# A change to a kernel

A Trainium2 kernel in raw Bass. Each change is traced through the code before it is run; then its result is given, and at the end why.

## The inputs

From the reference program:

~~~python
kernel_name = 'mk_dlrm_tower_d1_rec_r8_325c94'
~~~

The reference program's inputs, by name, type and shape:

~~~text
dense_ctx: float32 [2048, 16]
ids: int32 [2048, 40]
tbl_0: float32 [12500, 64]
tbl_1: float32 [1250, 64]
tbl_2: float32 [1250, 64]
tbl_3: float32 [125000, 64]
tbl_4: float32 [1250, 64]
tbl_5: float32 [12500, 64]
tbl_6: float32 [125000, 64]
tbl_7: float32 [1000, 64]
tbl_8: float32 [1000, 64]
tbl_9: float32 [125000, 64]
tbl_10: float32 [12500, 64]
tbl_11: float32 [1250, 64]
tbl_12: float32 [12500, 64]
tbl_13: float32 [1250, 64]
tbl_14: float32 [1000, 64]
tbl_15: float32 [1250, 64]
tbl_16: float32 [1250, 64]
tbl_17: float32 [1250, 64]
tbl_18: float32 [1250, 64]
tbl_19: float32 [1250, 64]
tbl_20: float32 [1000, 64]
tbl_21: float32 [1000, 64]
tbl_22: float32 [1250, 64]
tbl_23: float32 [1000, 64]
tbl_24: float32 [1250, 64]
tbl_25: float32 [12500, 64]
tbl_26: float32 [12500, 64]
tbl_27: float32 [1250, 64]
tbl_28: float32 [1250, 64]
tbl_29: float32 [12500, 64]
tbl_30: float32 [1250, 64]
tbl_31: float32 [1000, 64]
tbl_32: float32 [1000, 64]
tbl_33: float32 [1000, 64]
tbl_34: float32 [1000, 64]
tbl_35: float32 [1250, 64]
tbl_36: float32 [1250, 64]
tbl_37: float32 [1000, 64]
tbl_38: float32 [1000, 64]
tbl_39: float32 [1250, 64]
W_top1: float32 [796, 512]
b_top1: float32 [512]
W_top2: float32 [512, 256]
b_top2: float32 [256]
W_top3: float32 [256, 1]
L0_rec_W: float32 [780, 64, 64]
~~~

## The kernel

This version passes the check below.

~~~python
import concourse.bass as bass
import concourse.mybir as mybir
import numpy as np
from contextlib import ExitStack
B, F, D, DENSE = 2048, 40, 64, 16
N1, N2 = 512, 256
P128 = 128
GROUPS = 4
GB = B // GROUPS
TILES = GB // P128
PAIRS = F // 2
def unit_list():
    out = []
    for k in reversed(range(PAIRS)):
        out += [(k, jp) for jp in range(PAIRS - 1, k, -1)]
        if k % 2 == 0:
            out.append((k, k))
    return out
UNITS = unit_list()
NU = len(UNITS)
QUADS = NU // 2
ZT = 7
FIRST_QUADS = QUADS - 32 * (ZT // 2)
DENSE_ROW = 16
W_COLS = 2 * D
W_UNITS, W_SLOTS = 10, 3
W_LOADS = NU // W_UNITS
START = {}
for _n, (_k, _jp) in enumerate(UNITS):
    START.setdefault(_k, _n)
START[PAIRS - 1] = 0
def z_part(q):
    return (0, q) if q < FIRST_QUADS else (1 + (q - FIRST_QUADS) // 32, (q - FIRST_QUADS) % 32)
def part_end(p):
    return FIRST_QUADS + 32 * p
def z_place(block, half):
    part, at = z_part(block // 4)
    if part == 0:
        return 32 * (block % 4) + 2 * at + half, 0
    return 32 * (block % 4) + at, 2 * part - 1 + half
def unit_pairs(n):
    k, jp = UNITS[n]
    if k == jp:
        return [(0, 1, 2 * k, 2 * k + 1, False), (1, 0, 2 * k + 2, 2 * k + 3, True)]
    return [(b, h, 2 * k + b, 2 * jp + h, False) for b in range(2) for h in range(2)]
def z_slot(g, t):
    return ZT if t == 0 and g % 2 else t
U_SLOTS, P_SLOTS, STAGE_SLOTS = 3, 12, 6
BATCH = 2
RAMP_UNITS, UNITS_PER_PAIR, PAIR_LEAD = 130, 10, 14.5
RUN_PAIRS = 4
MLP_STEPS = N1 // P128 + N2 // P128 + 1
TOTAL = GROUPS * NU
def tr_at(m):
    g, r = divmod(m, PAIRS)
    if g == 0:
        first = START[PAIRS - 1 - r]
        return first - 0.5 + 0.01 * r if r < 9 else min(first - 4.5, 10.2 * r - 48)
    return RAMP_UNITS + UNITS_PER_PAIR * (m - PAIRS) + PAIR_LEAD + 0.3
def red_at(q):
    batch = 2 * q // BATCH
    return min((batch + 3) * BATCH - 0.5 + 0.0001 * (q % BATCH), TOTAL - 0.4 + 0.0001 * q)
def mlp_at(g, m):
    at = red_at((g + 1) * QUADS - 1)
    if g == GROUPS - 1:
        return at + 0.01 * (m + 1)
    return at + (m + 1) * BATCH + 0.1 + (BATCH if m >= 4 else 0) + (BATCH if m == 6 else 0)
def pe_order():
    steps = [(tr_at(m), ("tr", *divmod(m, PAIRS))) for m in range(GROUPS * PAIRS)]
    steps += [(n, ("main", *divmod(n, NU))) for n in range(TOTAL)]
    steps += [(red_at(q), ("red", *divmod(q, QUADS))) for q in range(GROUPS * QUADS)]
    steps += [(mlp_at(g, m), ("mlp", g, m)) for g in range(GROUPS) for m in range(MLP_STEPS)]
    return [s for _, s in sorted(steps, key=lambda x: x[0])]
PE_STEPS = pe_order()
U_USES = [s for s in PE_STEPS if s[0] != "red"]
U_AT = {s: k for k, s in enumerate(U_USES)}
STEP_US = {"main": 0.855, "red": 0.86, "tr": 0.68, "mlp": 4.7}
GATHER_GAP = 1.7
def gather_marks():
    ends, at, count = [], 0.0, {"main": 0, "red": 0, "tr": 0, "mlp": 0}
    for kind, *_ in PE_STEPS:
        at += STEP_US[kind]
        count[kind] += 1
        ends.append((at, kind, count[kind]))
    unit_end = {c: t for t, kind, c in ends if kind == "main"}
    marks, k = [], 0
    for m in range(PAIRS, GROUPS * PAIRS):
        due = unit_end[int(RAMP_UNITS + UNITS_PER_PAIR * (m - PAIRS))]
        for _ in range(2 * TILES):
            while ends[k][0] < due or ends[k][1] == "tr":
                k += 1
            marks.append(ends[k][1:])
            due = ends[k][0] + GATHER_GAP
    return marks
GATHER_MARKS = gather_marks()
ZP = 1 + ZT // 2
def act_order():
    steps = [(tr_at(m) + 0.001, ("v", *divmod(m, PAIRS))) for m in range(GROUPS * PAIRS)]
    steps += [(red_at(g * QUADS + part_end(p) - 1) + 0.001, ("z", g, p)) for g in range(GROUPS) for p in range(ZP)]
    steps += [(mlp_at(g, m) + 0.001, ("mlp", g, m)) for g in range(GROUPS) for m in range(MLP_STEPS)]
    return [s for _, s in sorted(steps, key=lambda x: x[0])]
def build(nc, ids, tables, dense_t, w_units, w1, b1, w2, b2, w3, y):
    fp32, i32 = mybir.dt.float32, mybir.dt.int32
    ALU = mybir.AluOpType
    ACT = mybir.ActivationFunctionType
    ctx = ExitStack()
    with ctx:
        def sb(name, shape, dt=fp32):
            return ctx.enter_context(nc.sbuf_tensor(name, shape, dt))
        def sem(name):
            return ctx.enter_context(nc.semaphore(name))
        V = sb("V", [P128, 2, PAIRS, GB])
        wf = sb("wf", [P128, W_SLOTS, W_UNITS * W_COLS])
        P = sb("P", [P128, P_SLOTS, 2, GB])
        z = sb("z", [P128, ZT + 1, GB])
        w1s = sb("w1s", [P128, ZT, N1])
        w2s = sb("w2s", [P128, N1 // P128, N2])
        w3s = sb("w3s", [P128, N2 // P128])
        b1s = sb("b1s", [P128, N1 // P128])
        b2s = sb("b2s", [P128, N2 // P128])
        h1 = sb("h1", [P128, N1 // P128, GB])
        h2 = sb("h2", [P128, N2 // P128, GB])
        ys = sb("ys", [P128, GB])
        stage = sb("stage", [P128, STAGE_SLOTS, TILES, P128])
        idx = sb("idx", [P128, GROUPS * TILES, F], i32)
        ident = sb("ident", [P128, P128])
        sel = sb("sel", [P128, 62])
        half = sb("half", [P128, 63])
        Ups = ctx.enter_context(nc.psum_tensor("Ups", [P128, U_SLOTS, 2, GB], fp32))
        Zps = ctx.enter_context(nc.psum_tensor("Zps", [P128, 2, GB], fp32))
        idx_loaded = sem("idx_loaded")
        rested = sem("rested")
        consts_loaded = sem("consts_loaded")
        ident_zeroed = sem("ident_zeroed")
        ident_ready = sem("ident_ready")
        sel_zeroed = sem("sel_zeroed")
        sel_ready = sem("sel_ready")
        gathered = [sem(f"gathered{n}") for n in range(STAGE_SLOTS)]
        wf_loaded = [sem(f"wf_loaded{n}") for n in range(W_SLOTS)]
        dense_loaded = sem("dense_loaded")
        tr_done = sem("tr_done")
        main_done = sem("main_done")
        red_done = sem("red_done")
        mlp_done = sem("mlp_done")
        mul_done = sem("mul_done")
        v_done = sem("v_done")
        z_done = sem("z_done")
        mlp_out = sem("mlp_out")
        y_written = sem("y_written")
        rest = ys[32:64, :]
        block = ctx.enter_context(nc.Block())
        def wait(eng, s, value):
            if value > 0:
                eng.wait_ge(s, value)
        @block.sync
        def _(sp):
            sp.dma_start(idx[:, :, :], ids).then_inc(idx_loaded, 16)
            for c in range(GROUPS * W_LOADS):
                if c == W_SLOTS:
                    for dst, src in (
                        (w1s[:, :, :], w1),
                        (w2s[:, :, :], w2.rearrange("(k p) n -> p k n", p=P128)),
                        (w3s[:, :], w3),
                        (b1s[:, :], b1),
                        (b2s[:, :], b2),
                    ):
                        sp.dma_start(dst, src).then_inc(consts_loaded, 16)
                wait(sp, main_done, (c - W_SLOTS + 1) * W_UNITS)
                x = c % W_LOADS
                sp.dma_start(wf[:, c % W_SLOTS, :], w_units[:, x * W_UNITS * W_COLS:(x + 1) * W_UNITS * W_COLS]
                             ).then_inc(wf_loaded[c % W_SLOTS], 16)
            sp.wait_ge(y_written, 16 * GROUPS)
        @block.gpsimd
        def _(pool):
            pool.memset(ident[:, :], 0.0).then_inc(ident_zeroed, 1)
            pool.wait_ge(ident_zeroed, 1)
            pool.affine_select(out=ident[:, :], in_=ident[:, :], compare_op=ALU.not_equal, fill=1.0, base=0,
                               pattern=[[-1, P128]], channel_multiplier=1).then_inc(ident_ready, 1)
            pool.wait_ge(idx_loaded, 16)
            pool.wait_ge(ident_ready, 1)
            rests = 0
            for m in range(GROUPS * PAIRS):
                g, r = divmod(m, PAIRS)
                wait(pool, tr_done, m - STAGE_SLOTS + 1)
                for t in range(TILES):
                    for f in range(2):
                        if m >= PAIRS:
                            kind, count = GATHER_MARKS[2 * TILES * (m - PAIRS) + 2 * t + f]
                            pool.wait_ge({"main": main_done, "red": red_done, "mlp": mlp_done}[kind], count)
                        field = 2 * (PAIRS - 1 - r) + f
                        pool.indirect_dma_start(
                            out=stage[:, m % STAGE_SLOTS, t, D * f:D * f + D], out_offset=None, in_=tables[field][:, :],
                            in_offset=bass.IndirectOffsetOnAxis(ap=idx[:, g * TILES + t, field:field + 1], axis=0),
                        ).then_inc(gathered[m % STAGE_SLOTS], 16)
                        if RUN_PAIRS <= m < PAIRS or (t, f) == (TILES - 1, 1):
                            rests += 1
                            pool.memset(rest, 0.0).then_inc(rested, 1)
                            pool.wait_ge(rested, rests)
        @block.scalar
        def _(act):
            for kind, g, x in act_order():
                if kind == "v":
                    m = g * PAIRS + x
                    slot = U_AT[("tr", g, x)] % U_SLOTS
                    act.wait_ge(tr_done, m + 1)
                    wait(act, mul_done, (g - 1) * NU)
                    act.copy(V[:, g % 2, PAIRS - 1 - x, :], Ups[:, slot, 0, :]).then_inc(v_done, 1)
                elif kind == "z":
                    act.wait_ge(red_done, g * QUADS + part_end(x))
                    if g and x:
                        act.wait_ge(mlp_done, (g - 1) * MLP_STEPS + 4)
                    if g > 1 and not x:
                        act.wait_ge(mlp_done, (g - 2) * MLP_STEPS + 4)
                    if x:
                        act.copy(z[:, 2 * x - 1:2 * x + 1, :], Zps[:, :, :]).then_inc(z_done, 1)
                    else:
                        act.copy(z[:, z_slot(g, 0), :], Zps[:, 0, :]).then_inc(z_done, 1)
                        act.wait_ge(z_done, g * ZP + 1)
                        act.dma_start(z[DENSE_ROW:DENSE_ROW + DENSE, z_slot(g, 0), :],
                                      dense_t[:, g * GB:(g + 1) * GB]).then_inc(dense_loaded, 16)
                else:
                    slot = U_AT[("mlp", g, x)] % U_SLOTS
                    if g == 0 and x == 0:
                        act.wait_ge(consts_loaded, 16 * 5)
                    act.wait_ge(mlp_done, g * MLP_STEPS + x + 1)
                    if x < 4:
                        act.activation(h1[:, x, :], Ups[:, slot, 0, :], ACT.Relu, bias=b1s[:, x:x + 1]
                                       ).then_inc(mlp_out, 1)
                    elif x < 6:
                        act.activation(h2[:, x - 4, :], Ups[:, slot, 0, :], ACT.Relu, bias=b2s[:, x - 4:x - 3]
                                       ).then_inc(mlp_out, 1)
                    else:
                        wait(act, y_written, 16 * g)
                        act.copy(ys[0:1, :], Ups[0:1, slot, 0, :]).then_inc(mlp_out, 1)
                        act.wait_ge(mlp_out, (g + 1) * MLP_STEPS)
                        act.dma_start(y[g * GB:(g + 1) * GB, :].rearrange("n o -> o n"), ys[0:1, :]
                                      ).then_inc(y_written, 16)
        @block.vector
        def _(dve):
            dve.memset(sel[:, :], 0.0).then_inc(sel_zeroed, 1)
            dve.wait_ge(sel_zeroed, 1)
            dve.memset(sel[0:D, 30:31], 1.0).then_inc(sel_ready, 1)
            dve.memset(sel[D:P128, 31:32], 1.0).then_inc(sel_ready, 1)
            dve.memset(half[:, :], 0.0).then_inc(sel_zeroed, 1)
            dve.wait_ge(sel_zeroed, 2)
            dve.memset(half[:, 31:32], 1.0).then_inc(sel_ready, 1)
            for n in range(TOTAL):
                g, x = divmod(n, NU)
                k, jp = UNITS[x]
                slot = U_AT[("main", g, x)] % U_SLOTS
                if k == jp:
                    v = V[:, g % 2, k:k + 2, :]
                else:
                    v = V[:, g % 2, jp:jp + 1, :].to_broadcast([P128, 2, GB])
                dve.wait_ge(main_done, n + 1)
                wait(dve, red_done, (n - P_SLOTS) // 2 + 1)
                dve.tensor_tensor(P[:, n % P_SLOTS, :, :], Ups[:, slot, :, :], v, ALU.mult).then_inc(mul_done, 1)
        @block.tensor
        def _(pe):
            pe.wait_ge(ident_ready, 1)
            pe.wait_ge(sel_ready, 3)
            def wait_slot(step):
                k = U_AT[step] - U_SLOTS
                if k < 0:
                    return
                kind, g, x = U_USES[k]
                if kind == "main":
                    pe.wait_ge(mul_done, g * NU + x + 1)
                elif kind == "tr":
                    pe.wait_ge(v_done, g * PAIRS + x + 1)
                else:
                    pe.wait_ge(mlp_out, g * MLP_STEPS + x + 1)
            for step in PE_STEPS:
                kind, g, x = step
                if kind != "red":
                    wait_slot(step)
                    slot = U_AT[step] % U_SLOTS
                if kind == "tr":
                    m = g * PAIRS + x
                    pe.wait_ge(gathered[m % STAGE_SLOTS], 16 * 2 * TILES * (m // STAGE_SLOTS + 1))
                    for t in range(TILES):
                        last = pe.transpose(Ups[:, slot, 0, P128 * t:P128 * (t + 1)], stage[:, m % STAGE_SLOTS, t, :],
                                            ident[:, :])
                    last.then_inc(tr_done, 1)
                elif kind == "main":
                    n = g * NU + x
                    k, jp = UNITS[x]
                    c, u = divmod(n, W_UNITS)
                    if u == 0:
                        pe.wait_ge(wf_loaded[c % W_SLOTS], 16 * (c // W_SLOTS + 1))
                    pe.wait_ge(v_done, g * PAIRS + PAIRS - k)
                    for strip in range(4):
                        for b in range(2):
                            rows, out = slice(D * b, D * b + D), slice(32 * strip, 32 * strip + 32)
                            pair = k + 1 if b and k == jp else k
                            at = u * W_COLS + 32 * strip
                            last = pe.matmul(Ups[out, slot, b, :], wf[rows, c % W_SLOTS, at:at + 32],
                                             V[rows, g % 2, pair, :], start=True, stop=True)
                    last.then_inc(main_done, 1)
                elif kind == "red":
                    part, at = z_part(x)
                    pe.wait_ge(mul_done, g * NU + 2 * x + 2)
                    if at == 0:
                        wait(pe, z_done, g * ZP + part)
                    for strip in range(4):
                        n = g * NU + 2 * x + strip // 2
                        out = slice(32 * strip, 32 * strip + 32)
                        start, stop = at == 0, x + 1 == part_end(part)
                        if part == 0:
                            last = pe.matmul(Zps[out, 0, :], sel[:, 30 - 2 * at:62 - 2 * at],
                                             P[:, n % P_SLOTS, strip % 2, :], start=start, stop=stop)
                            continue
                        for h in range(2):
                            rows = slice(D * h, D * h + D)
                            last = pe.matmul(Zps[out, h, :], half[rows, 31 - at:63 - at],
                                             P[rows, n % P_SLOTS, strip % 2, :], start=start, stop=stop)
                    last.then_inc(red_done, 1)
                elif x < 4:
                    if x == 0:
                        pe.wait_ge(consts_loaded, 16 * 5)
                        pe.wait_ge(dense_loaded, 16 * (g + 1))
                    for k in range(ZT):
                        if x == 0 and k in (0, ZT - 2):
                            pe.wait_ge(z_done, g * ZP + (ZP if k else ZP - 1))
                        last = pe.matmul(Ups[:, slot, 0, :], w1s[:, k, P128 * x:P128 * (x + 1)], z[:, z_slot(g, k), :],
                                         start=k == 0, stop=k == ZT - 1)
                    last.then_inc(mlp_done, 1)
                elif x < 6:
                    for k in range(4):
                        if x == 4:
                            pe.wait_ge(mlp_out, g * MLP_STEPS + k + 1)
                        last = pe.matmul(Ups[:, slot, 0, :], w2s[:, k, P128 * (x - 4):P128 * (x - 3)], h1[:, k, :],
                                         start=k == 0, stop=k == 3)
                    last.then_inc(mlp_done, 1)
                else:
                    for k in range(2):
                        pe.wait_ge(mlp_out, g * MLP_STEPS + 5 + k)
                        last = pe.matmul(Ups[0:1, slot, 0, :], w3s[:, k:k + 1], h2[:, k, :], start=k == 0, stop=k == 1)
                    last.then_inc(mlp_done, 1)
def kernel(**inputs):
    import concourse.bacc as bacc
    from concourse.bass_utils import run_bass_kernel_spmd
    W = np.asarray(inputs["L0_rec_W"])
    W1 = np.asarray(inputs["W_top1"])
    first = {}
    for i in range(F):
        first[i] = sum(F - 1 - a for a in range(i))
    wu = np.zeros((2, D, NU, 2, D), W.dtype)
    w1 = np.zeros((P128, ZT, N1), W1.dtype)
    for n in range(NU):
        for block, half, i, j, turned in unit_pairs(n):
            pair = first[i] + j - i - 1
            wu[block, :, n, half, :] = W[pair].T if turned else W[pair]
            row, tile = z_place(2 * n + block, half)
            w1[row, tile] = W1[pair]
    pairs = F * (F - 1) // 2
    w1[DENSE_ROW:DENSE_ROW + DENSE, 0] = W1[pairs:]
    arrays = {
        "ids": np.ascontiguousarray(np.asarray(inputs["ids"]).reshape(B // P128, P128, F).transpose(1, 0, 2)),
        "dense_t": np.ascontiguousarray(np.asarray(inputs["dense_ctx"]).T),
        "w_units": wu.reshape(P128, NU * W_COLS),
        "w1": w1,
        "b1": np.ascontiguousarray(np.asarray(inputs["b_top1"]).reshape(-1, P128).T),
        "w2": np.ascontiguousarray(inputs["W_top2"]),
        "b2": np.ascontiguousarray(np.asarray(inputs["b_top2"]).reshape(-1, P128).T),
        "w3": np.ascontiguousarray(np.asarray(inputs["W_top3"]).reshape(-1, P128).T),
    }
    for f in range(F):
        arrays[f"tbl_{f}"] = np.ascontiguousarray(inputs[f"tbl_{f}"])
    nc = bacc.Bacc("TRN2", target_bir_lowering=False, num_devices=1)
    t = {k: nc.dram_tensor(k, a.shape, mybir.dt.from_np(a.dtype), kind="ExternalInput").ap()
         for k, a in arrays.items()}
    y = nc.dram_tensor("y", [B, 1], mybir.dt.float32, kind="ExternalOutput").ap()
    build(nc, t["ids"], [t[f"tbl_{f}"] for f in range(F)], t["dense_t"], t["w_units"], t["w1"], t["b1"],
          t["w2"], t["b2"], t["w3"], y)
    r = run_bass_kernel_spmd(nc, [arrays], core_ids=[0])
    return r.results[0]["y"]
~~~

## The check

Each version is built for the chip and then run in the instruction-level simulator with its race detector on. The run must end, and the outputs must be finite and agree with the reference within bounds. A version can fail by a data race, a semaphore race, a deadlock, NaN or inf, wrong values, a read of memory that it has not written, or a refusal by the build. The simulator fills memory that was never written with NaN and refuses most reads of bytes that still belong to an earlier tile.

## Change 1, to the kernel above

~~~diff
--- before.py
+++ after.py
@@ -47,7 +47,7 @@
     return ZT if t == 0 and g % 2 else t
 U_SLOTS, P_SLOTS, STAGE_SLOTS = 3, 12, 6
 BATCH = 2
-RAMP_UNITS, UNITS_PER_PAIR, PAIR_LEAD = 130, 10, 14.5
+RAMP_UNITS, UNITS_PER_PAIR, PAIR_LEAD = 120, 10, 17.5
 RUN_PAIRS = 4
 MLP_STEPS = N1 // P128 + N2 // P128 + 1
 TOTAL = GROUPS * NU
@@ -55,7 +55,7 @@
     g, r = divmod(m, PAIRS)
     if g == 0:
         first = START[PAIRS - 1 - r]
-        return first - 0.5 + 0.01 * r if r < 9 else min(first - 4.5, 10.2 * r - 48)
+        return first - 0.5 + 0.01 * r if r < 9 else min(first - 4.5, 7.3 * r - 24)
     return RAMP_UNITS + UNITS_PER_PAIR * (m - PAIRS) + PAIR_LEAD + 0.3
 def red_at(q):
     batch = 2 * q // BATCH
@@ -75,22 +75,31 @@
 U_USES = [s for s in PE_STEPS if s[0] != "red"]
 U_AT = {s: k for k, s in enumerate(U_USES)}
 STEP_US = {"main": 0.855, "red": 0.86, "tr": 0.68, "mlp": 4.7}
-GATHER_GAP = 1.7
+GATHER_GAP = 1.5
 def gather_marks():
     ends, at, count = [], 0.0, {"main": 0, "red": 0, "tr": 0, "mlp": 0}
     for kind, *_ in PE_STEPS:
         at += STEP_US[kind]
         count[kind] += 1
-        ends.append((at, kind, count[kind]))
+        if kind != "tr":
+            ends.append((at, kind, count[kind]))
     unit_end = {c: t for t, kind, c in ends if kind == "main"}
     marks, k = [], 0
     for m in range(PAIRS, GROUPS * PAIRS):
-        due = unit_end[int(RAMP_UNITS + UNITS_PER_PAIR * (m - PAIRS))]
+        start = unit_end[int(RAMP_UNITS + UNITS_PER_PAIR * (m - PAIRS))]
+        due = start if m == PAIRS else max(due, start)
         for _ in range(2 * TILES):
-            while ends[k][0] < due or ends[k][1] == "tr":
+            last = k
+            while ends[k][0] < due:
                 k += 1
-            marks.append(ends[k][1:])
-            due = ends[k][0] + GATHER_GAP
+            if ends[k][1] == "mlp" and ends[k][0] - due > GATHER_GAP / 2 and k > last:
+                k = max(last, k - 1)
+            if k == last and marks:
+                marks.append(None)
+                due += GATHER_GAP
+            else:
+                marks.append(ends[k][1:])
+                due = max(ends[k][0], due) + GATHER_GAP
     return marks
 GATHER_MARKS = gather_marks()
 ZP = 1 + ZT // 2
@@ -184,18 +193,19 @@
                 wait(pool, tr_done, m - STAGE_SLOTS + 1)
                 for t in range(TILES):
                     for f in range(2):
-                        if m >= PAIRS:
-                            kind, count = GATHER_MARKS[2 * TILES * (m - PAIRS) + 2 * t + f]
+                        mark = GATHER_MARKS[2 * TILES * (m - PAIRS) + 2 * t + f] if m >= PAIRS else None
+                        if mark:
+                            kind, count = mark
                             pool.wait_ge({"main": main_done, "red": red_done, "mlp": mlp_done}[kind], count)
+                        elif m >= PAIRS or m >= RUN_PAIRS and f == 0 and t % 2 == 0:
+                            rests += 1
+                            pool.memset(rest, 0.0).then_inc(rested, 1)
+                            pool.wait_ge(rested, rests)
                         field = 2 * (PAIRS - 1 - r) + f
                         pool.indirect_dma_start(
                             out=stage[:, m % STAGE_SLOTS, t, D * f:D * f + D], out_offset=None, in_=tables[field][:, :],
                             in_offset=bass.IndirectOffsetOnAxis(ap=idx[:, g * TILES + t, field:field + 1], axis=0),
                         ).then_inc(gathered[m % STAGE_SLOTS], 16)
-                        if RUN_PAIRS <= m < PAIRS or (t, f) == (TILES - 1, 1):
-                            rests += 1
-                            pool.memset(rest, 0.0).then_inc(rested, 1)
-                            pool.wait_ge(rested, rests)
         @block.scalar
         def _(act):
             for kind, g, x in act_order():
~~~

### Trace

1. Hunks in order.
 - Constants: `RAMP_UNITS` 130→120 and `PAIR_LEAD` 14.5→17.5. They move the group 1 to 3 transposes in `PE_STEPS`, and with them the `Ups` slots from `U_AT`, the ACT order and the gather starts.
 - `tr_at`: group 0, r≥9, now uses `7.3 * r - 24`. It touches the same things.
 - `GATHER_GAP` and `gather_marks`: new spacing, a `None` mark, a step back before a long mlp step. It touches waits on `main_done`, `red_done` and `mlp_done`.
 - Pool loop: the rest memset moves before the gather and its condition changes. It touches `rest` (`ys[32:64, :]`), `rested`, and the issue time of writes to `stage`.

2. Base numbers. PAIRS=20; NU = 190+10 = 200; QUADS=100; FIRST_QUADS=4; TOTAL=800. `START[19-r]` for r=0..12 is 0,0,2,4,8,12,18,24,32,40,50,60,72. `START[0]`=180.

3. Are group 0 transposes still in m order and ahead of their readers? r<9 gives -0.5, -0.49, up to 31.58 at r=8. r=9 gives min(35.5, 41.7)=35.5; r=10 gives min(45.5, 49)=45.5; r=11 gives min(55.5, 56.3)=55.5; r=12 gives min(67.5, 63.6)=63.6; r=15 gives 85.5; r=19 gives min(175.5, 114.7)=114.7. The sequence rises, so `tr_done` ≥ m+1 still names transpose m. Every key is below its `START`: for r<9 it is `first - 0.5 + 0.01 * r`, and from r=9 the `min` keeps it at or below `first - 4.5`.

4. Groups 1 to 3: the key is 120 + 10(m-20) + 17.8, so m=20 sits at 137.8, above 114.7. Against the unit that needs it in group 1: r=6 at 197.8 against 218; r=8 at 217.8 against 232; r=9 at 227.8 against 240; r=10 at 237.8 against 250; r=12 at 257.8 against 272; r=19 at 327.8 against 380. Groups 2 and 3 shift both sides by 200. So `pe.wait_ge(v_done, g * PAIRS + PAIRS - k)` always names transposes earlier in the PE stream.

5. Do equal sort keys let ACT and PE disagree? Red keys are 2q+5.5 plus 0.0001 for odd q. The r=15 key, 85.5, can tie with q=40, whose ACT counterpart does not exist: z copies follow q=3, 35, 67 and 99, at 11.5, 75.5, 139.5 and 203.5. ACT keys are the PE keys plus 0.001. Transposes of later groups end in .8; mlp keys are 205.6, 207.6, 209.6, 211.6, 215.6, 217.6, 221.6 and their shifts. ACT therefore meets its `v`, `z` and `mlp` work in PE order.

6. Earlier transposes write V earlier: could they overtake readers? `wait(act, mul_done, (g - 1) * NU)` for g=2 waits for 200, which are all the multiplies of group 0; each follows its matmuls through `main_done`. V[:, 0] is then free. The PE position of m=40 is 337.8, far beyond unit 199, so that wait is satisfiable. For g=3 it is 400 against 537.8. Group 1 writes the other half, never used before.

7. The `Ups` ring. A use at index k takes slot k%3 and waits in `wait_slot` for the evacuation of use k-3, whatever its kind. The schedule changes the kinds, not the rule. For a main predecessor that is `mul_done`, for a transpose `v_done`, for an mlp `mlp_out`. Each slot spans two whole 2 KiB banks, so a PE write and a DVE or ACT read of one bank are ordered. The Trainium skill's PSUM page makes a same bank-and-quadrant overlap an error; this wait excludes it. Two groups never open in the same bank of `Ups`, because all matmuls of a use are contiguous for mlp, and red accumulates only in `Zps`.

8. Does the P ring interact with the moves? DVE n waits for red (n-12)//2, placed near n-6.5, before main n. Neither key changed.

9. Can a mark name a step after the transpose its gather feeds? That would be a deadlock. Non-transpose steps cost about 0.857, and a 1.5 gap rounds to two steps. Eight gathers take about 14 to 16 steps from the start, or roughly 10 units at three steps per two units. For m=20 the first mark is `unit_end[120]`, the end of unit 119, and the last is near unit 130; the transpose is at 137.8. Good for one pair, but `due = max(due, start)` carries lateness.

10. Does the carried lateness grow? A pair period of ten units has 15 non-transpose steps and one transpose, 13.53 us. Eight gathers at two steps each would take 16 steps. When the transpose directly follows a mark, the next step end is 0.68+0.855 = 1.535 later, at least 1.5, so that gather takes one step. A one-step drift changes the parity and reaches that case next time, so drift stays at a step or two against a slack of about eight units. When it is early, `start` resets it.

11. Around mlp, each step takes 4.7 us, so the same time spans fewer units and lateness falls. The step back `k = max(last, k - 1)` only moves a mark earlier. `None` advances `due` by 1.5 within a step already reached. For m=79 the start is `unit_end[710]` and the transpose is at 727.8, below 800, so `ends[k]` stays in range. On the first trip `due = start` is set at m==PAIRS, before any `max(due, start)`.

12. Pool self-dependence: gather m waits `tr_done` ≥ m-5. Transpose m-6 sits at 77.8+10(m-20), before the start mark at 120+10(m-20). Program order on Pool puts gathers m-1 before m, and their transposes need nothing later. No cycle is found.

13. `mark` unpacking: `None` falls to the `elif`; a tuple is truthy. `kind` is never "tr", since `ends` omits it, so the dictionary lookup holds. `count` is the cumulative count of that kind and each of the three semaphores has PE as its sole incrementer, in program order.

14. The rest memset: `rests += 1`, increment, then a wait for `rests` before anything else on Pool. Two memsets of `rest` are thus ordered, and one engine alone increments `rested`. ACT writes and sends only `ys[0:1, :]`; partitions 32 to 63 are disjoint. With fewer rests, does any gather lose an ordering? The rest never waited on a DMA; the write to `stage` is guarded by `tr_done`, and the read by `gathered[m % STAGE_SLOTS]` reaching 64 multiples-of-two sums, 128 per use.

15. Correction to step 14's wording: the threshold is 16·2·4 = 128 per use, times m//6+1. All eight gathers of a use must land, and the next use of that slot begins only after its transpose, so no later increment fills the count. The first four pairs now run 32 gathers with no rest between them; the DMA page sets no count that 128-row gathers visibly exceed, and the removed memset did not hold back completions anyway.

16. Weighing: the riskiest new access is the earlier transpose into `Ups` with its copy into V; `wait_slot` and `wait(act, mul_done, (g - 1) * NU)` close it. The riskiest wait is a carried gather mark, closed by eight units of slack to `tr_at`. Arithmetic on the data is untouched. The forecast is a pass, with small doubt left on the hand-traced mark drift.

Verdict before the run: it passes the check (chance of passing: 94 in 100).

### Result

The version passed the check.

## Why change 1 passed

A near version deadlocked:

~~~text
DeadlockException: Deadlock detected!
simulate(): machine quiescent with 13 timeline(s) still parked — deadlock:
  Core 0: PE waits for PL, PL waits for PE.
  Core 0: PE is stuck at I-11605 (Matmult, kernel.py:292): gathered4 (Sem111) is 1008 and must be >= 1024. PL I-1681 (DMACopy, kernel.py:205) would add 16, but comes 1 instruction after I-1680, where PL is stuck; 40 more instructions would add to it.
  Core 0: PL is stuck at I-1680 (RegisterMove, just before kernel.py:205): main_done (Sem118) is 398 and must be >= 399. PE I-11618 (Matmult, kernel.py:307) would add 1, but comes 12 instructions after I-11605, where PE is stuck; 401 more instructions would add to it.
[cut]
~~~

From that version to this one:

~~~diff
--- before.py
+++ after.py
@@ -76,5 +76,5 @@
 U_AT = {s: k for k, s in enumerate(U_USES)}
 STEP_US = {"main": 0.855, "red": 0.86, "tr": 0.68, "mlp": 4.7}
-GATHER_GAP = 1.7
+GATHER_GAP = 1.5
 def gather_marks():
     ends, at, count = [], 0.0, {"main": 0, "red": 0, "tr": 0, "mlp": 0}
~~~

The rule, from the code, is that no mark may wait for a PE step that follows the transpose its gather feeds. The delicate place is the lateness kept by `due = max(due, start)`. Ten units hold 15 steps and one transpose: 8.55 + 4.3 + 0.68 = 13.53 us.

With 1.7, a step after a transpose ends 0.68 + 0.855 = 1.535 later, too soon, so away from mlp steps every gather takes two steps: 16 per 15-step period. The marks slip one step per pair. The message shows the end of this: `gathered4` must reach 1024 = 128·8, so m = 46, whose transpose has key 120 + 260 + 17.8 = 397.8. It stands at 1008, one gather short. That gather waits for `main_done` 399, unit 398, which PE issues after the transpose. PE and Pool wait on each other.

`GATHER_GAP = 1.5` admits the 1.535 us step. Seven gathers of two steps and one of one step make 15, so the pattern locks to the pair. The kernel before the change used 1.7 safely because `due = unit_end[...]` restarted every pair.

The trace in hindsight. The forecast was right. Steps 9 and 10 decided it: they ask whether a mark can pass its transpose, and find the 1.535 step that stops the slip. The near run confirms that this margin matters.

Step 5 is false in two details, both at the end of group 3. "Red keys are 2q+5.5 plus 0.0001 for odd q" leaves out the cap in `red_at`, which puts the last two, q = 398 and 399, at 799.6398 and 799.6399. The other is this: "mlp keys are 205.6, 207.6, 209.6, 211.6, 215.6, 217.6, 221.6 and their shifts". For group 3 `mlp_at` returns `at + 0.01 * (m + 1)`, with at = 799.6399, so its keys run from about 799.65 to 799.71. They still follow the last z copy, so the order holds.

Step 12's "Transpose m-6 sits at 77.8+10(m-20)" holds only from m = 26. For m = 20 to 25 that transpose belongs to group 0, with keys from 78.2 to 114.7, which are still before the start marks, so the conclusion stands.

Step 14's threshold wording was corrected in step 15. The pass settles step 15's doubt about the removed rests for the simulator only; on a chip it is not run.

To carry over. When a generated wait schedule starts carrying lateness from one period to the next, round its gap up to real step ends and check that a period's waits still fit in the period, ahead of the consumer they feed.
